# A change to a kernel

A Trainium2 kernel in raw Bass. Each change is traced through the code before it is run; then its result is given, and at the end why.

## The inputs

The reference program's inputs, by name, type and shape:

~~~text
x: float32 [16, 512, 128]
adj: float32 [512, 512]
L0_gnn_alpha_train: float32 [512]
L0_gnn_w: float32 [128, 128]
L0_gnn_d: float32 [128]
L0_gnn_fc_in_w: float32 [128, 128]
L0_gnn_fc_in_b: float32 [128]
L1_gnn_W1: float32 [128, 128]
L1_gnn_b1: float32 [128]
L1_gnn_W2: float32 [128, 128]
L1_gnn_b2: float32 [128]
~~~

## The kernel

This version passes the check below. Parts that the changes do not touch are left out, as marked.

~~~python
import math
import numpy as np
import concourse.bass as bass
from concourse import mybir
from contextlib import ExitStack
F32 = mybir.dt.float32
ALU = mybir.AluOpType
ACT = mybir.ActivationFunctionType
AX = mybir.AxisListType
P = 128
N = 512
T = N // P
D = 128
B = 16
C = B * D
# ... lines 16 to 22 stand in the diff
EPS = 2.0 ** -24
LN_EPS = 1e-5
TINY = 1e-34
BIG = 1024.0
# ... lines 27 to 36 left out
INV = 7
def shape_constants():
# ... lines 39 to 42 left out
    sib = np.zeros((P, INV, P))
# ... lines 44 to 46 left out
    return {
        "c_ident": np.concatenate([np.eye(P), np.eye(P)[:, :1]], 1),
        "c_before": (c < k).reshape(P, T * N),
        "c_notafter": (BIG * (c <= k)).reshape(P, T * N),
# ... lines 51 to 58 stand in the diff
    }
class Chain:
    def __init__(self, eng, sem):
        self.eng, self.sem, self.n = eng, sem, 0
# ... lines 63 to 65 left out
    def post(self, ins):
        ins.then_inc(self.sem, 1)
        self.n += 1
    def sync(self):
        self.eng.wait_ge(self.sem, self.n)
# ... lines 71 to 73 left out
    def wait(self, number):
        self.eng.wait_ge(self.sem, number)
    def restart(self):
        self.sync()
        self.eng.sem_clear(self.sem)
        self.n = 0
# ... lines 80 to 82 left out
def wide(ap, n):
    return ap.unsqueeze(2).broadcast_to([ap.shape[0], ap.shape[1], n])
def eig_gnn(nc, x, adj, alpha, w, d, fcw, fcb, W1, b1, W2, b2, consts, out, stop=99):
    ctx = ExitStack()
    with ctx:
        def sb(name, shape):
            return ctx.enter_context(nc.sbuf_tensor(name, shape, F32))
        def sem(name):
            return ctx.enter_context(nc.semaphore(name))
        ps = [ctx.enter_context(nc.psum_tensor(f"ps{i}", [P, N], F32)) for i in range(8)]
        ident = sb("ident", [P, P + 1])
# ... lines 94 to 101 stand in the diff
        before = sb("before", [P, T, N])
        notafter = sb("notafter", [P, T, N])
        ones = sb("ones", [P, P])
# ... lines 105 to 123 left out
        AsT = sb("AsT", [P, T, N])
        UR = sb("UR", [P, 2 * T * N])
        U = UR[:, 0:T * N].rearrange("p (t n) -> p t n", t=T)
        m3 = UR[:, T * N:2 * T * N].rearrange("p (t n) -> p t n", t=T)
        pairs = UR[:, :].rearrange("p (t n s) -> p t n s", t=T, s=2)
# ... lines 129 to 135 stand in the diff
        small = sb("small", [P, 64])
        eye = sb("eye", [P, 2, N // 2])
        Vt = sb("Vt", [P, T, N])
        lam = sb("lam", [P, T])
        junk = sb("junk", [P, N])
# ... lines 141 to 146 left out
        masks_loaded = sem("masks_loaded")
# ... lines 148 to 167 left out
        unit_cleared = sem("unit_cleared")
# ... lines 169 to 183 left out
        s_ready = sem("s_ready")
        panel_ready = sem("panel_ready")
# ... lines 186 to 192 stand in the diff
        tridiagonal_ready = sem("tridiagonal_ready")
        pool_chain = sem("pool_chain")
        vt_zeroed = sem("vt_zeroed")
        merge_chain = sem("merge_chain")
# ... lines 197 to 214 left out
        x_normalised = sem("x_normalised")
        iota_loaded = sem("iota_loaded")
        gram_ready = sem("gram_ready")
        triangles_ready = sem("triangles_ready")
# ... lines 219 to 252 left out
        permutation_ready = sem("permutation_ready")
        sorted_rows_ready = sem("sorted_rows_ready")
# ... lines 255 to 268 left out
        new_vectors_stored = sem("new_vectors_stored")
        BF16 = mybir.dt.bfloat16
        lanes = sb("lanes", [P, 48, T])
        split = ctx.enter_context(nc.sbuf_tensor("split", [P, 4, 2 * T], BF16))
        blocks = sb("blocks", [P, 6, T])
# ... lines 274 to 277 left out
        flat_of = lambda m: m.rearrange("p t n -> p (t n)")
        spare = h[:, 1, T * N // 2:T * N]
        place = 0
        sel, low, nac = [], [], []
        for kind in (sel, low, nac):
# ... lines 283 to 296 stand in the diff
        GROUPS = B // 4
        lnu = AsT[:, 0, 0:6 * GROUPS * T * 4].rearrange("p (q u b) -> p q u b", q=6, b=4)
# ... lines 299 to 304 left out
        couplings4 = base4[:, len(LEVELS):2 * len(LEVELS), :]
        by_group = lambda v: v.rearrange("p (a b) -> p a b", a=T)
        reflectors_t = AsT
        WN, WNt, WB, WBt = (by_group(AsT[:, i, :]) for i in range(T))
        WX, WXt = by_group(leafsel[:, :]), by_group(eye[:, :, :].rearrange("p a b -> p (a b)"))
# ... lines 310 to 321 left out
        NOTE = small[:, 23:24]
# ... lines 323 to 327 left out
        scratch = [junk[:, :], eye[:, :, :].rearrange("p a b -> p (a b)"), leafsel[:, :], iota[:, :]]
# ... lines 329 to 379 left out
        Mrow, AH = before, notafter
# ... lines 381 to 391 left out
        def _(sp):
            sp.dma_start(m1[:, :, :], adj.rearrange("(j p) n -> p j n", p=P)).then_inc(adj_loaded, 16)
            sp.dma_start(ident[:, :], consts["c_ident"]).then_inc(tables_loaded, 16)
            sp.dma_start(lower[:, :], consts["c_lower"]).then_inc(tables_loaded, 16)
            sp.dma_start(al4[:, :], alpha.rearrange("(j p) -> p j", p=P), allow_slow_non_contiguous=True).then_inc(alpha_loaded, 16)
            for dst, src in ((dcol, d), (b1col, b1), (fcbcol, fcb)):
                sp.dma_start(dst[:, :], src.rearrange("(p o) -> p o", o=1)).then_inc(weights_loaded, 16)
            sp.dma_start(b2_r[:, :], b2.partition_broadcast(P)).then_inc(weights_loaded, 16)
            for dst, src in ((wmat, w), (fcw_s, fcw), (W1s, W1), (W2s, W2)):
                sp.dma_start(dst[:, :], src).then_inc(weights_loaded, 16)
# ... lines 402 to 404 left out
            for dst, name in ((base4[:, :, :], "c_base"), (own[:, :, :], "c_own")):
                sp.dma_start(dst, consts[name].rearrange("p (a b) -> p a b", a=dst.shape[1])).then_inc(masks_loaded, 16)
            sp.dma_start(upper[:, :], consts["c_upper"]).then_inc(masks_loaded, 16)
# ... lines 408 to 418 stand in the diff
                sp.wait_ge(result_ready, 4 * (u + 1))
                sp.dma_start(out[4 * grp:4 * grp + 4, m * P:(m + 1) * P, :].rearrange("b p d -> p b d"),
                             xs[:, m, cols].rearrange("p (b d) -> p b d", b=4)).then_inc(result_written, 16)
            sp.wait_ge(result_written, 16 * GROUPS * T)
        @block.tensor
        def _(pe):
# ... lines 425 to 586 left out
            for k in range(N - 1):
# ... lines 588 to 668 left out
                if n_on > 1:
                    pe.wait_ge(y_ready, k + 1)
                    nc.tensor.matmul(ps[3][:, 8:10], ones[:, :], CY, start=True, stop=True).then_inc(cy_ready, 1)
# ... lines 672 to 677 left out
                    next(state, None)
# ... lines 679 to 700 stand in the diff
                        pe.wait_ge(wbw_stored, s)
# ... lines 702 to 739 left out
            def coupling_rows(li):
                b = LEVELS[li]
                pe.wait_ge(couplings_z_ready, li + 1)
                if b < P:
                    nw = T * b
# ... lines 745 to 747 left out
                else:
                    spread(ps[0], lam)
                    spread(ps[1], lanes[:, 0, :]).then_inc(z_rows_ready, 1)
            products = reflector_products()
            for li, b in enumerate(LEVELS):
                final = b == N
                packed = b < P
# ... lines 755 to 770 stand in the diff
                            last = nc.tensor.matmul(ps[0][:, win], split[:, 3, j:j + 1].broadcast_to([P, P]), perm16[:, j, win],
                                                    start=(j == js[0]), stop=(j == js[-1]))
                    last.then_inc(sorted_rows_ready, 1)
                    for half in range(2):
                        for w0, wl, js in windows(b):
                            win = slice(w0, w0 + wl)
                            for part in range(NPART):
                                for j in js:
                                    last = nc.tensor.matmul(
                                        ps[2 + half][:, win],
                                        split[:, part, half * T + j:half * T + j + 1].broadcast_to([P, P]),
# ... lines 782 to 792 stand in the diff
                    js = range(win.start // P, win.stop // P)
# ... lines 794 to 815 left out
                if not final:
# ... lines 817 to 819 left out
                    else:
                        for w0, wl, js in windows(b):
                            win = slice(w0, w0 + wl)
                            for r in js:
# ... lines 824 to 829 stand in the diff
                            if stored:
# ... lines 831 to 852 left out
            def back(u):
# ... lines 854 to 858 left out
                for j in range(T):
# ... lines 860 to 866 stand in the diff
                    if n >= 2:
# ... lines 868 to 898 left out
        def _(pool):
# ... lines 900 to 940 left out
            for k in range(N - 1):
# ... lines 942 to 946 left out
                ts(GT, XN, 0.0, None, ALU.is_gt).then_inc(signs_ready, 1)
                if k < N - 2:
# ... lines 949 to 953 left out
                    tt(BETAQ, erow[:, k:k + 1], RQ, ALU.mult).then_inc(bq_ready, 1)
# ... lines 955 to 957 left out
                if k % PANEL == PANEL - 1:
                    z.restart()
# ... lines 960 to 974 stand in the diff
                    pool.wait_ge(bw_ready, s)
                z.post(tt(WB, WN, couple, ALU.mult))
                tt(WBt, WNt, couple, ALU.mult).then_inc(couplings_ready, 1)
# ... lines 978 to 985 left out
        def _(act):
            act.wait_ge(alpha_loaded, 16)
            nc.scalar.activation(c4[:, 13, :], al4[:, :], ACT.Exp, scale=-1.0).then_inc(gate_exp_ready, 1)
            act.wait_ge(degrees_ready, 1)
            nc.scalar.activation(c4[:, 9, :], c4[:, 8, :], ACT.Sqrt).then_inc(degree_roots_ready, 1)
# ... lines 991 to 1101 left out
            for k in range(N - 1):
# ... lines 1103 to 1127 left out
                if not final:
# ... lines 1129 to 1151 left out
                    nc.scalar.activation(pairs[:, tp, k, 0:1], ident[:, pp:pp + 1], ACT.Identity, scale=U1,
                                         bias=pairs[:, tp, k, 0:1]).then_inc(u_ready, 1)
# ... lines 1154 to 1158 left out
                if stage:
                    kb, step, index, t0, n0 = stage
# ... lines 1161 to 1167 left out
                pass
            if stop <= 2:
# ... lines 1170 to 1175 stand in the diff
                    nc.scalar.activation(WX1, ps[5][:, :], ACT.Copy, scale=-1.0)
                    nc.scalar.activation(WX2, ps[6][:, :], ACT.Copy, scale=-1.0).then_inc(bw_stored, 1)
# ... lines 1178 to 1182 left out
                for grp in range(T):
# ... lines 1184 to 1188 left out
                    nc.scalar.activation(WX2, ps[6][:, :], ACT.Copy, scale=-1.0).then_inc(wuv_stored, 1)
                    yield
                    act.wait_ge(uwuv_ready, grp + 1)
                    for j in range(grp, T):
# ... lines 1193 to 1198 stand in the diff
                used = slice(1, min(T * b, N) + 1)
                nc.scalar.activation(rows[9][:, used], rows[4][:, used], ACT.Sqrt).then_inc(z_roots_ready, 1)
# ... lines 1201 to 1205 left out
                for n in range(NEWTON + 1):
                    act.wait_ge(discriminant_ready, li * (NEWTON + 1) + n + 1)
# ... lines 1208 to 1213 stand in the diff
                for i in range(T):
                    win = window(b, i)
# ... lines 1216 to 1223 stand in the diff
                last.then_inc(new_vectors_stored, 1)
            if stop <= 4:
                return
            def unit_squares(u):
                grp, m, cols = back_unit(u)
                act.wait_ge(means_ready, u + 1)
                for i in range(4):
                    mine = slice(m * C + grp * N + i * D, m * C + grp * N + (i + 1) * D)
                    nc.scalar.activation(m1w[:, m * N + i * D:m * N + (i + 1) * D], hT[:, mine], ACT.Square, bias=lnu[:, 1, u, i:i + 1],
                                         accum_out=lnu[:, 2, u, i:i + 1]).then_inc(unit_squares_ready, 1)
            def unit_deviation(u):
                act.wait_ge(unit_variances_ready, u + 1)
                nc.scalar.activation(lnu[:, 4, u, :], lnu[:, 3, u, :], ACT.Sqrt).then_inc(unit_deviations_ready, 1)
# ... lines 1237 to 1255 left out
        def _(dve):
# ... lines 1257 to 1467 left out
            nc.vector.memset(small[:, 61:62], LN_EPS).then_inc(eps_ready, 1)
            for k in range(N - 1):
# ... lines 1470 to 1479 left out
                    ts(na4, a4, -1.0, None, ALU.mult).then_inc(gate_ready, 1)
                householder(k)
# ... lines 1482 to 1507 stand in the diff
                g(nc.vector.tensor_reduce(dst, scratch, AX.X, ALU.add))
            def own_value(dst, src):
                for j in range(T):
# ... lines 1511 to 1566 stand in the diff
                    nw, z4 = T * b, L(0)
                    lanes_of = lambda i: own_rhs[:, i * nw:(i + 1) * nw].rearrange("p (t c) -> p t c", t=T)
                    table = sel[li].unsqueeze(1).broadcast_to([P, T, b])
# ... lines 1570 to 1580 stand in the diff
            for li, b in enumerate(LEVELS):
                packed = b < P
                nw = T * b if packed else N
# ... lines 1584 to 1588 left out
                blk = lambda i: blocks[:, i, 0:nb]
                each = lambda r: r.rearrange("p (q t) -> p q t", t=b)
# ... lines 1591 to 1599 stand in the diff
                if packed:
                    cuts = ae2[:, cut].rearrange("p (t q) -> p t q", t=T)
# ... lines 1602 to 1634 left out
                else:
                    dve.wait_ge(late_tables_loaded, 16 * 2)
                    for j in range(T):
                        win = window(b, j)
                        g.post(ts(m2w[:, j, win], keyr[:, win], key4[:, j:j + 1], None, ALU.is_lt, ALU.add,
                                  accum_out=r1[:, j:j + 1]))
# ... lines 1641 to 1646 left out
                    for j in range(T):
# ... lines 1648 to 1677 stand in the diff
                g(tt(z2, zs, zs, ALU.mult))
                g(ts(z2, z2, TINY, None, ALU.max))
                zd = row(3)
                dve.wait_ge(sorted_rows_ready, 3 * li + 3)
# ... lines 1682 to 1729 left out
                if packed:
                    most, basis = slice(0, nw - 1), inv[:, 1, 0:nw]
                    g.post(tt(junk[:, 0:nw], ps[4][:, 0:nw], cc, ALU.mult))
                    g(tt(prod[:, most], ps[4][:, 1:nw], after_of(8)[:, most], ALU.mult))
# ... lines 1734 to 1740 stand in the diff
                        win = window(b, r)
                        most = slice(win.start, win.stop - 1)
# ... lines 1743 to 1747 left out
                nc.vector.tensor_copy(NOTE, ones[:, 0:1]).then_inc(basis_ready, 1)
# ... lines 1749 to 1910 left out
                for n in range(NEWTON):
                    secular(t4, gR, gL, True)
                    g(tt(q16, hi, lo, ALU.subtract))
                    g.post(stt(out=neg, in0=q16, scalar=SAFE, in1=neg, op0=ALU.mult, op1=ALU.mult))
# ... lines 1915 to 1920 stand in the diff
                g(tt(x1, t4, act4, ALU.mult))
# ... lines 1922 to 1924 left out
                vectors = weighted[0] if packed else None
# ... lines 1926 to 1936 left out
                ts(L(29), sum1, TINY, None, ALU.max).then_inc(square_lengths_ready, 1)
# ... lines 1938 to 1944 left out
                else:
                    for j in range(T):
                        win = window(b, j)
                        mine = slice(j * P, (j + 1) * P)
# ... lines 1949 to 1951 left out
                if b < N:
# ... lines 1953 to 1956 left out
                    else:
                        for j in range(T):
                            win = window(b, j)
                            g.post(stt(out=m2w[:, j, win], in0=m1[:, j, win], scalar=1.0, in1=ps[2][:, win],
                                       op0=ALU.mult, op1=ALU.mult, accum_out=z4[:, j:j + 1]))
# ... lines 1962 to 1968 stand in the diff
            def back_sums(u):
                grp, m, cols = back_unit(u)
                dve.wait_ge(back_ready, u + 1)
                for i in range(4):
                    mine = slice(grp * N + i * D, grp * N + (i + 1) * D)
                    stt(out=hT[:, m * C + mine.start:m * C + mine.stop], in0=ps[6 + u % 2][:, i * D:(i + 1) * D], scalar=1.0,
                        in1=xs[:, m, mine], op0=ALU.mult, op1=ALU.add, accum_out=lnu[:, 0, u, i:i + 1]).then_inc(back_stored, 1)
# ... lines 1976 to 1980 left out
            dve.wait_ge(x_normalised, T * B)
# ... lines 1982 to 2018 left out
def kernel(**inputs):
# ... lines 2020 to 2022 left out
    arrays, args, consts = {}, [], {}
    for name in _INS:
        a = np.ascontiguousarray(inputs[name])
        arrays[f"in_{name}"] = a
        args.append(nc.dram_tensor(f"in_{name}", a.shape, mybir.dt.from_np(a.dtype), kind="ExternalInput").ap())
# ... lines 2028 to 2030 left out
        consts[name] = nc.dram_tensor(name, a.shape, F32, kind="ExternalInput").ap()
# ... lines 2032 to 2035 left out
~~~

## The check

Each version is built for the chip and then run in the instruction-level simulator with its race detector on. The run must end, and the outputs must be finite and agree with the reference within bounds. A version can fail by a data race, a semaphore race, a deadlock, NaN or inf, wrong values, a read of memory that it has not written, or a refusal by the build. The simulator fills memory that was never written with NaN and refuses most reads of bytes that still belong to an earlier tile.

## Change 1, to the kernel above

~~~diff
--- before.py
+++ after.py
@@ -16,7 +16,7 @@
 STEPS = 8
 BINOMIAL = [[math.comb(n, i) for i in range(STEPS + 1)] for n in range(STEPS + 1)]
 DT = 1.0 / STEPS
-LEVELS = [2, 4, 8, 16, 32, 64, 128, 256, 512]
+LEVELS = [4, 8, 16, 32, 64, 128, 256, 512]
 PACKED = [b for b in LEVELS if b < P]
 PRODUCTS_FROM = 32
 NORMS_FROM = 292
@@ -51,8 +51,12 @@
         "c_iota": np.broadcast_to(np.arange(N)[None], (P, N)),
         "c_base": np.stack([(k[:, :, 0] // b) * b for b in LEVELS] +
                            [0.5 ** 0.5 * (k[:, :, 0] % b == b // 2 - 1) for b in LEVELS] +
-                           [0.5 ** 0.5 * (k[:, :, 0] % b == b // 2) for b in LEVELS], 1).reshape(P, 3 * len(LEVELS) * T),
-        "c_own": np.stack([(p[:, None] // b == q[None] // b) for b in PACKED], 1).reshape(P, len(PACKED) * P),
+                           [0.5 ** 0.5 * (k[:, :, 0] % b == b // 2) for b in LEVELS] +
+                           [k[:, :, 0] % 2 == 0], 1).reshape(P, (3 * len(LEVELS) + 1) * T),
+        "c_own": np.stack([(p[:, None] // b == q[None] // b) for b in PACKED + [2]], 1).reshape(P, (len(PACKED) + 1) * P),
+        "c_lanes": np.concatenate([p[:, None] % b == np.arange(b)[None] for b in PACKED] +
+                                  [np.arange(b)[None] < p[:, None] % b for b in PACKED] +
+                                  [BIG * (np.arange(b)[None] <= p[:, None] % b) for b in PACKED], 1),
         "c_sib": sib.reshape(P, INV * P),
         "c_upper": (q[None] > p[:, None]),
         "c_lower": (q[None] < p[:, None]),
@@ -94,8 +98,8 @@
         iota = sb("iota", [P, N])
         G = sb("G", [P, STEPS, P])
         leafsel = sb("leafsel", [P, N])
-        base4 = sb("base4", [P, 3 * len(LEVELS), T])
-        own = sb("own", [P, len(PACKED), P])
+        base4 = sb("base4", [P, 3 * len(LEVELS) + 1, T])
+        own = sb("own", [P, len(PACKED) + 1, P])
         sib = sb("sib", [P, INV, P])
         upper = sb("upper", [P, P])
         lower = sb("lower", [P, P])
@@ -129,7 +133,6 @@
         flat = UR[:, :].rearrange("p (t m) -> p t m", t=T)
         m1 = sb("m1", [P, T, N])
         m2 = sb("m2", [P, T, N])
-        drow = sb("drow", [P, N])
         erow = sb("erow", [P, N + 2])
         am = sb("am", [P, N + 8])
         qrow = sb("qrow", [P, N])
@@ -186,7 +189,18 @@
         panel_copied = sem("panel_copied")
         panel_added = sem("panel_added")
         diagonal_ready = sem("diagonal_ready")
-        diagonal_row_ready = sem("diagonal_row_ready")
+        pair_columns_ready = sem("pair_columns_ready")
+        pairs_swapped = sem("pairs_swapped")
+        pair_squares_ready = sem("pair_squares_ready")
+        pair_roots_ready = sem("pair_roots_ready")
+        pair_tangents_ready = sem("pair_tangents_ready")
+        pair_secants_ready = sem("pair_secants_ready")
+        pair_vectors_ready = sem("pair_vectors_ready")
+        scales_ready = sem("scales_ready")
+        scales_spread = sem("scales_spread")
+        lane_tables_loaded = sem("lane_tables_loaded")
+        gram_stored = sem("gram_stored")
+        gram_diagonal_ready = sem("gram_diagonal_ready")
         vectors_taken = sem("vectors_taken")
         vectors_packed = sem("vectors_packed")
         householder_chain = sem("householder_chain")
@@ -283,14 +297,10 @@
             for b in PACKED:
                 kind.append(spare[:, place:place + b])
                 place += b
-        own16 = [spare[:, place + li * P // 2:place + (li + 1) * P // 2].bitcast(BF16) for li in range(len(PACKED))]
-        place += len(PACKED) * P // 2
+        lane_tables = spare[:, 0:place]
         coupled_basis = spare[:, place:place + T * PACKED[-1]]
-        own_rhs = h[:, 3, 2 * N:2 * N + 2 * T * PACKED[-1]]
-        parts16 = h[:, 1, 0:T * N // 2].bitcast(BF16)
+        own_rhs = h[:, 3, 2 * N:2 * N + 3 * T * PACKED[-1]]
         m2w = h[:, 3, :].rearrange("p (t n) -> p t n", t=T)
-        U_row = h[:, 2, N:2 * N]
-        own_m = h[:, 2, 2 * N:2 * N + 3 * P].rearrange("p (a b) -> p a b", a=3)
         NPART = 3
         m1w = m1[:, :, :].rearrange("p t n -> p (t n)")
         lnr = hT[:, 4 * N:4 * N + 6 * T * B].rearrange("p (q i) -> p q i", q=6)
@@ -408,11 +418,14 @@
             sp.wait_ge(euler_stored, EULER_GROUPS)
             sp.dma_start(sib[:, :, :], consts["c_sib"].rearrange("p (a b) -> p a b", a=INV)).then_inc(masks_loaded, 16)
             sp.wait_ge(tridiagonal_ready, 1)
+            sp.wait_ge(x_normalised, T * B)
+            sp.dma_start(lane_tables, consts["c_lanes"]).then_inc(lane_tables_loaded, 16)
             sp.dma_start(iota[:, :], consts["c_iota"]).then_inc(iota_loaded, 16)
+            sp.wait_ge(diagonal_ready, 1)
             for dst, name in ((before[:, :, :], "c_before"), (notafter[:, :, :], "c_notafter")):
                 sp.dma_start(dst, consts[name].rearrange("p (a b) -> p a b", a=T)).then_inc(late_tables_loaded, 16)
             if stop <= 4:
-                sp.wait_ge(new_vectors_stored, len(LEVELS))
+                sp.wait_ge(new_vectors_stored, len(LEVELS) + 1)
                 return
             for u in range(GROUPS * T):
                 grp, m, cols = back_unit(u)
@@ -679,22 +692,25 @@
                 keep_clock(halves_of[k][2])
             for _ in state:
                 pass
-            pe.wait_ge(diagonal_ready, 1)
-            nc.tensor.matmul(ps[0][:, 0:1], ident[:, 0:1].broadcast_to([P, P]), small[:, 40:41], start=True, stop=True)
-            for j in range(T):
-                at = slice(max(j * P, 1), (j + 1) * P)
-                last = nc.tensor.matmul(ps[0][:, at], ones[:, :], junk[:, at], start=True, stop=True)
-            last.then_inc(diagonal_row_ready, 1)
             if stop <= 2:
                 return
-            pe.wait_ge(vectors_packed, 1)
-            for grp in range(T):
-                for j in range(T):
-                    last = nc.tensor.matmul(ps[7][:, grp * P:(grp + 1) * P], U[:, j, grp * P:(grp + 1) * P],
-                                            U[:, j, grp * P:(grp + 1) * P], start=(j == 0), stop=(j == T - 1))
-            last.then_inc(gram_ready, 1)
+            pe.wait_ge(masks_loaded, 16 * 4)
+            pe.wait_ge(pair_columns_ready, 1)
+            nc.tensor.matmul(ps[3][:, 0:T], sib[:, 0, :], lam[:, :], start=True, stop=True)
+            nc.tensor.matmul(ps[3][:, T:2 * T], sib[:, 0, :], couplings4[:, 0, :], start=True, stop=True).then_inc(pairs_swapped, 1)
+            pe.wait_ge(scales_ready, 1)
+            nc.tensor.matmul(ps[1][:, 0:P], small[:, 21:22].broadcast_to([P, P]), ident[:, 0:P],
+                             start=True, stop=True).then_inc(scales_spread, 1)
+            def reflector_gram():
+                pe.wait_ge(vectors_packed, T)
+                for grp in range(T):
+                    for j in range(T):
+                        last = nc.tensor.matmul(ps[7][:, grp * P:(grp + 1) * P], U[:, j, grp * P:(grp + 1) * P],
+                                                U[:, j, grp * P:(grp + 1) * P], start=(j == 0), stop=(j == T - 1))
+                last.then_inc(gram_ready, 1)
             def reflector_products():
                 one = ident[:, 0:P]
+                pe.wait_ge(triangles_ready, 2 * T)
                 for s in range(INV):
                     pe.wait_ge(couplings_ready, s + 1)
                     if s:
@@ -755,16 +771,13 @@
                 nw = T * b if packed else N
                 if li == 0:
                     coupling_rows(0)
-                pe.wait_ge(permutation_ready, li + 1)
                 if packed:
-                    part = lambda i: parts16[:, i * nw:(i + 1) * nw]
-                    nc.tensor.matmul(ps[0][:, 0:nw], own16[li], part(6), start=True, stop=True).then_inc(sorted_rows_ready, 1)
-                    for half in range(2):
-                        for i in range(NPART):
-                            last = nc.tensor.matmul(ps[2 + half][:, 0:nw], own16[li], part(half * NPART + i),
-                                                    start=(i == 0), stop=(i == NPART - 1))
-                        last.then_inc(sorted_rows_ready, 1)
+                    for i, bank in enumerate((ps[0], ps[2], ps[3])):
+                        pe.wait_ge(permutation_ready, 3 * li + i + 1)
+                        nc.tensor.matmul(bank[:, 0:nw], own[:, li, :], own_rhs[:, i * nw:(i + 1) * nw],
+                                         start=True, stop=True).then_inc(sorted_rows_ready, 1)
                 else:
+                    pe.wait_ge(permutation_ready, 3 * (li + 1))
                     for w0, wl, js in windows(b):
                         win = slice(w0, w0 + wl)
                         for j in js:
@@ -782,11 +795,10 @@
                                         perm16[:, j, win], start=(part == 0 and j == js[0]),
                                         stop=(part == NPART - 1 and j == js[-1]))
                         last.then_inc(sorted_rows_ready, 1)
-                if li:
-                    pe.wait_ge(new_vectors_stored, li)
+                pe.wait_ge(new_vectors_stored, li + 1)
                 for r in range(T):
                     if packed:
-                        last = nc.tensor.matmul(ps[4][:, r * b:(r + 1) * b], Vt[:, r, r * P:(r + 1) * P] if li else ident[:, 0:P],
+                        last = nc.tensor.matmul(ps[4][:, r * b:(r + 1) * b], Vt[:, r, r * P:(r + 1) * P],
                                                 flat_of(m1[:, :, :])[:, r * b:(r + 1) * b], start=True, stop=True)
                         continue
                     win = window(b, r)
@@ -824,6 +836,8 @@
                                 last = nc.tensor.matmul(ps[2][:, win], couplings4[:, li + 1, r:r + 1].broadcast_to([P, P]), m2[:, r, win],
                                                         start=(r == js[0]), stop=(r == js[-1]))
                     last.then_inc(coupled_rows_ready, 1)
+                    if li == 0:
+                        reflector_gram()
                     if b >= PRODUCTS_FROM:
                         for _ in range(NEWTON + 1):
                             stored = next(products, None)
@@ -860,7 +874,7 @@
                     last = nc.tensor.matmul(ps[6 + u % 2][:, :], A[:, j, m * P:(m + 1) * P], h[:, j, cols],
                                             start=(j == 0), stop=(j == T - 1))
                 last.then_inc(back_ready, 1)
-            pe.wait_ge(new_vectors_stored, len(LEVELS))
+            pe.wait_ge(new_vectors_stored, len(LEVELS) + 1)
             pe.wait_ge(x_normalised, T * B)
             for n in range(B + 2):
                 if n < B:
@@ -960,15 +974,12 @@
             z.restart()
             if stop <= 2:
                 return
-            pool.wait_ge(tridiagonal_ready, 1)
-            pool.wait_ge(unit_cleared, 1)
-            z(nc.gpsimd.tensor_copy(Vt[:, :, :], pairs[:, :, :, 0]))
-            z.restart()
-            z(nc.gpsimd.tensor_copy(U, Vt[:, :, :]))
-            nc.gpsimd.memset(small[:, 60:61], 0.0).then_inc(vectors_packed, 1)
-            z.restart()
-            nc.gpsimd.memset(Vt[:, :, :], 0.0).then_inc(vt_zeroed, 1)
-            pool.wait_ge(triangles_ready, 1)
+            four = lambda m: m.unsqueeze(1).broadcast_to([P, T, P])
+            pool.wait_ge(masks_loaded, 16 * 4)
+            pool.wait_ge(gram_stored, 1)
+            z.post(tt(WN, WB, four(upper[:, :]), ALU.mult))
+            z(tt(WNt, WB, four(lower[:, :]), ALU.mult))
+            pool.wait_ge(gram_diagonal_ready, 1)
             for s in range(INV):
                 couple = sib[:, s:s + 1, :].broadcast_to([P, T, P])
                 if s:
@@ -1170,6 +1181,7 @@
                 return
             for _ in norms:
                 pass
+            L = lambda i: lanes[:, i, :]
             def reflector_copies():
                 for s in range(INV):
                     act.wait_ge(bw_ready, s + 1)
@@ -1193,6 +1205,27 @@
                         last = nc.scalar.activation(reflectors_t[:, j, :], ps[4 + j][:, :], ACT.Copy)
                     last.then_inc(reflected, 1)
                     yield
+            act.wait_ge(tridiagonal_ready, 1)
+            act.wait_ge(unit_cleared, 1)
+            for j in range(T):
+                nc.scalar.activation(Vt[:, j, :], pairs[:, j, :, 0], ACT.Copy).then_inc(vectors_taken, 1)
+            act.wait_ge(vectors_taken, T)
+            act.wait_ge(diagonal_ready, 1)
+            for j in range(T):
+                nc.scalar.activation(U[:, j, :], Vt[:, j, :], ACT.Copy).then_inc(vectors_packed, 1)
+            act.wait_ge(pair_squares_ready, 1)
+            nc.scalar.activation(L(43), L(42), ACT.Sqrt).then_inc(pair_roots_ready, 1)
+            act.wait_ge(pair_tangents_ready, 1)
+            nc.scalar.activation(L(43), L(42), ACT.Sqrt, bias=ones[:, 0:1]).then_inc(pair_secants_ready, 1)
+            act.wait_ge(vectors_packed, T)
+            for j in range(T):
+                nc.scalar.activation(Vt[:, j, :].rearrange("p (a b) -> p a b", a=T),
+                                     ones[:, :].unsqueeze(1).broadcast_to([P, T, P]), ACT.Copy, scale=0.0).then_inc(vt_zeroed, 1)
+            act.wait_ge(vt_zeroed, T)
+            act.wait_ge(pair_vectors_ready, 1)
+            for j in range(T):
+                last = nc.scalar.activation(Vt[:, j, j * P:(j + 1) * P], flat_of(m2[:, :, :])[:, j * P:(j + 1) * P], ACT.Copy)
+            last.then_inc(new_vectors_stored, 1)
             copies = reflector_copies()
             for li, b in enumerate(LEVELS):
                 act.wait_ge(z_squares_ready, li + 1)
@@ -1208,6 +1241,17 @@
                     nc.scalar.activation(lanes[:, 43, :], lanes[:, 42, :], ACT.Sqrt).then_inc(discriminant_root_ready, 1)
                     if PRODUCTS_FROM <= b < N:
                         next(copies, None)
+                    if li == 0 and n == 2:
+                        act.wait_ge(gram_ready, 1)
+                        nc.scalar.activation(AsT[:, 2, :], ps[7][:, :],
+                                             ACT.Copy).then_inc(gram_stored, 1)
+                    if li == 1 and n == 0:
+                        act.wait_ge(gram_diagonal_ready, 1)
+                        for grp in range(T):
+                            nc.scalar.activation(WX[:, grp, :], ident[:, 0:P], ACT.Copy,
+                                                 scale=L(47)[:, grp:grp + 1]).then_inc(triangles_ready, 1)
+                            nc.scalar.activation(WXt[:, grp, :], ident[:, 0:P], ACT.Copy,
+                                                 scale=L(47)[:, grp:grp + 1]).then_inc(triangles_ready, 1)
                 act.wait_ge(square_lengths_ready, li + 1)
                 nc.scalar.activation(lanes[:, 30, :], lanes[:, 29, :], ACT.Sqrt).then_inc(lengths_ready, 1)
                 act.wait_ge(coefficients_transposed, li + 1)
@@ -1216,8 +1260,6 @@
                     last = nc.scalar.activation(A[:, i, win], ps[4 + i][:, win], ACT.Copy)
                 last.then_inc(coefficients_t_stored, 1)
                 act.wait_ge(new_vectors_ready, li + 1)
-                if li == 0:
-                    act.wait_ge(vt_zeroed, 1)
                 for j in range(T):
                     win = window(b, j)
                     last = nc.scalar.activation(Vt[:, j, win], ps[4 + j][:, win], ACT.Copy)
@@ -1482,26 +1524,45 @@
                 if k % PANEL == PANEL - 1:
                     h_.restart()
             next_reflected(N - 2)
-            h_.post(nc.vector.memset(erow[:, N - 1:N + 2], 0.0))
+            L = lambda i: lanes[:, i, :]
+            nc.vector.memset(erow[:, N - 1:N + 2], 0.0).then_inc(tridiagonal_ready, 1)
+            if stop <= 2:
+                return
+            d4, e4, ep4 = L(2), L(3), L(4)
+            spans = []
             for j in range(T):
                 first = max(j * P, 1)
                 at, diagonal = slice(first - 1, (j + 1) * P - 1), junk[:, first:(j + 1) * P]
-                h_(stt(out=diagonal, in0=pairs[:, j, at, 0], scalar=2.0, in1=pairs[:, j, at, 1], op0=ALU.mult, op1=ALU.mult))
-                h_(tt(diagonal, diagonal, AH[:, j, at], ALU.add))
-                h_.post(tt(diagonal, diagonal, ident[:, first - j * P:P], ALU.mult))
+                spans.append((at, diagonal, ident[:, first - j * P:P]))
+                h_.post(stt(out=diagonal, in0=pairs[:, j, at, 0], scalar=2.0, in1=pairs[:, j, at, 1], op0=ALU.mult, op1=ALU.mult))
+            has_products = h_.n
+            dve.wait_ge(tridiagonal_ready, 1)
+            for j in range(T):
+                mine = slice(j * P, (j + 1) * P)
+                h_.post(stt(out=scratch[2][:, mine], in0=erow[:, mine], scalar=1.0, in1=ident[:, 0:P],
+                            op0=ALU.mult, op1=ALU.mult, accum_out=e4[:, j:j + 1]))
+            h_.wait(has_products)
+            for j in range(T):
+                at, diagonal, own_place = spans[j]
+                h_.post(tt(diagonal, diagonal, AH[:, j, at], ALU.add))
+            has_diagonals = h_.n
+            for j in range(T):
+                at, diagonal, own_place = spans[j]
+                h_.post(stt(out=scratch[1][:, max(j * P, 1):(j + 1) * P], in0=erow[:, at], scalar=1.0, in1=own_place,
+                            op0=ALU.mult, op1=ALU.mult, accum_out=ep4[:, j:j + 1]))
+            h_.wait(has_diagonals)
+            for j in range(T):
+                at, diagonal, own_place = spans[j]
+                h_.post(stt(out=diagonal, in0=diagonal, scalar=1.0, in1=own_place, op0=ALU.mult, op1=ALU.mult,
+                            accum_out=d4[:, j:j + 1]))
             h_.sync()
-            nc.vector.tensor_copy(NOTE, ones[:, 0:1]).then_inc(diagonal_ready, 1)
-            dve.wait_ge(diagonal_row_ready, 1)
-            h_(nc.vector.tensor_copy(drow[:, :], ps[0][:, :]))
-            nc.vector.tensor_copy(NOTE, ones[:, 0:1]).then_inc(tridiagonal_ready, 1)
-            if stop <= 2:
-                return
+            stt(out=d4[:, 0:1], in0=ident[:, 0:1], scalar=small[:, 40:41], in1=d4[:, 0:1],
+                op0=ALU.mult, op1=ALU.add).then_inc(diagonal_ready, 1)
             def magnitude(out, x):
                 return nc.vector.scalar_tensor_tensor(out=out, in0=x, scalar=-1.0, in1=x, op0=ALU.mult, op1=ALU.max)
             g = Chain(dve, merge_chain)
             dve.wait_ge(x_normalised, T * B)
             dve.wait_ge(masks_loaded, 16 * 4)
-            L = lambda i: lanes[:, i, :]
             U32 = mybir.dt.uint32
             def taken_of(dst, rows_, table, scratch):
                 g(tt(scratch, rows_, table, ALU.mult))
@@ -1511,56 +1572,71 @@
                     g.post(stt(out=junk[:, j * P:(j + 1) * P], in0=src[:, j * P:(j + 1) * P], scalar=1.0,
                                in1=ident[:, 0:P], op0=ALU.mult, op1=ALU.mult, accum_out=dst[:, j:j + 1]))
                 g.sync()
-            sg, ae2, u = qrow, am[:, 0:N], U_row
+            ae2 = am[:, 0:N]
             ORG = small[:, 20:21]
-            g.post(ts(sg[:, :], erow[:, 0:N], 0.0, 2.0, ALU.is_ge, ALU.mult))
-            g(magnitude(ae2, erow[:, 0:N]))
-            g.post(nc.vector.tensor_reduce(small[:, 21:22], ae2, AX.X, ALU.max))
-            g.post(ts(junk[:, :], drow[:, :], 1.0, None, ALU.add))
-            g(ts(sg[:, :], sg[:, :], -1.0, None, ALU.add))
-            g.post(nc.vector.tensor_reduce(small[:, 22:23], junk[:, :], AX.X, ALU.max, apply_absolute_value=True))
-            dleaf = drow[:, :]
-            g(tt(dleaf[:, 0:N - 1], dleaf[:, 0:N - 1], ae2[:, 0:N - 1], ALU.subtract))
-            g(tt(dleaf[:, 1:N], dleaf[:, 1:N], ae2[:, 0:N - 1], ALU.subtract))
-            own_value(lam, dleaf)
-            g.post(ts(ae2, ae2, 2.0, None, ALU.mult))
-            g.post(nc.vector.memset(u[:, 0:1], 0.0))
-            g.post(tt(ORG, small[:, 21:22], small[:, 22:23], ALU.max))
-            g(nc.vector.tensor_copy(u[:, 1:N], sg[:, 0:N - 1]))
-            own_value(L(0), u)
-            signs4 = L(0).unsqueeze(1).broadcast_to([P, len(LEVELS), T])
-            g(tt(base4[:, 2 * len(LEVELS):, :], base4[:, 2 * len(LEVELS):, :], signs4, ALU.mult))
-            g(tt(couplings4, couplings4, base4[:, 2 * len(LEVELS):, :], ALU.add))
+            even4 = base4[:, 3 * len(LEVELS), :]
+            sided = base4[:, 2 * len(LEVELS):3 * len(LEVELS), :]
+            el4, er4, eu4, sg4, ab4, sq4, dl4, ad4, f4, rs4, tan4, et4, zt4 = (L(i) for i in range(5, 18))
+            g.post(magnitude(el4, e4))
+            g.post(magnitude(er4, ep4))
+            g.post(tt(eu4, e4, ep4, ALU.subtract))
+            g.post(ts(sg4, ep4, 0.0, 2.0, ALU.is_ge, ALU.mult))
+            dve.wait_ge(diagonal_ready, 1)
+            g(tt(lam[:, :], d4, el4, ALU.subtract))
+            g.post(tt(eu4, eu4, even4, ALU.mult))
+            g.post(ts(sg4, sg4, -1.0, None, ALU.add))
+            g(tt(lam[:, :], lam[:, :], er4, ALU.subtract))
+            g.post(tt(eu4, eu4, ep4, ALU.add))
+            g(tt(sided, sided, sg4.unsqueeze(1).broadcast_to([P, len(LEVELS), T]), ALU.mult))
+            tt(couplings4, couplings4, sided, ALU.add).then_inc(pair_columns_ready, 1)
+            g.post(magnitude(ab4, eu4))
+            g.post(stt(out=sq4, in0=eu4, scalar=4.0, in1=eu4, op0=ALU.mult, op1=ALU.mult))
+            g(ts(d4, d4, 1.0, None, ALU.add))
+            nc.vector.tensor_reduce(small[:, 21:22], lanes[:, 2:4, :].rearrange("p a t -> p (a t)"), AX.X, ALU.max,
+                                    apply_absolute_value=True).then_inc(scales_ready, 1)
+            dve.wait_ge(pairs_swapped, 1)
+            g(tt(dl4, ps[3][:, 0:T], lam[:, :], ALU.subtract))
+            g(tt(ad4, dl4, dl4, ALU.mult))
+            tt(L(42), ad4, sq4, ALU.add).then_inc(pair_squares_ready, 1)
+            g(stt(out=f4, in0=dl4, scalar=0.0, in1=even4, op0=ALU.is_equal, op1=ALU.mult))
+            g.post(magnitude(ad4, dl4))
+            g(stt(out=f4, in0=dl4, scalar=0.0, in1=f4, op0=ALU.is_gt, op1=ALU.add))
+            g.post(tt(lam[:, :], lam[:, :], ab4, ALU.add))
+            g(ts(f4, f4, 2.0, -1.0, ALU.mult, ALU.add))
+            g(stt(out=f4, in0=f4, scalar=2.0, in1=eu4, op0=ALU.mult, op1=ALU.mult))
+            dve.wait_ge(pair_roots_ready, 1)
+            g(tt(rs4, L(43), ad4, ALU.add))
+            g(ts(rs4, rs4, TINY, None, ALU.max))
+            g(nc.vector.reciprocal(rs4, rs4))
+            g(tt(tan4, f4, rs4, ALU.mult))
+            g(ts(tan4, tan4, -1.0, 1.0, ALU.max, ALU.min))
+            tt(L(42), tan4, tan4, ALU.mult).then_inc(pair_tangents_ready, 1)
+            pair_vectors = lanes[:, 18:20, :].rearrange("p a t -> p (a t)").rearrange("p (t c) -> p t c", c=2)
+            g.post(tt(et4, eu4, tan4, ALU.mult))
+            g.post(tt(zt4, ps[3][:, T:2 * T], tan4, ALU.mult))
+            g(stt(out=rs4, in0=tan4, scalar=1.0, in1=even4, op0=ALU.add, op1=ALU.mult))
+            g.post(tt(lam[:, :], lam[:, :], et4, ALU.subtract))
+            g.post(tt(zt4, couplings4[:, 0, :], zt4, ALU.subtract))
+            g.post(tt(pair_vectors[:, :, 0], rs4, tan4, ALU.subtract))
+            g.post(ts(pair_vectors[:, :, 1], rs4, -1.0, 1.0, ALU.mult, ALU.add))
+            dve.wait_ge(pair_secants_ready, 1)
+            g(nc.vector.reciprocal(ad4, L(43)))
+            g(tt(L(0), zt4, ad4, ALU.mult))
+            g.post(tt(pair_vectors, pair_vectors, wide(ad4, 2), ALU.mult))
             edges = hT[:, 0:15 * 540].rearrange("p (i x) -> p i x", x=540)
             g.post(nc.vector.memset(edges[:, :, 0:1], 0.0))
-            for li, b in enumerate(PACKED):
-                blocks_last = lambda m: m.rearrange("p (q c) -> p c q", c=b)
-                g.post(nc.vector.tensor_reduce(sel[li], blocks_last(ident[:, 0:P]), AX.X, ALU.add))
-                g.post(nc.vector.tensor_copy(own16[li], own[:, li, :]))
-                g(tt(junk[:, 0:P], lower[:, :], own[:, li, :], ALU.mult))
-                g(nc.vector.tensor_reduce(low[li], blocks_last(junk[:, 0:P]), AX.X, ALU.add))
-                g(tt(nac[li], low[li], sel[li], ALU.add))
-                g(ts(nac[li], nac[li], BIG, None, ALU.mult))
-            def triangles_begun():
-                dve.wait_ge(gram_ready, 1)
+            def gram_diagonal():
+                dve.wait_ge(gram_stored, 1)
                 for grp in range(T):
-                    g.post(stt(out=junk[:, grp * P:(grp + 1) * P], in0=ps[7][:, grp * P:(grp + 1) * P], scalar=1.0, in1=ident[:, 0:P],
+                    g.post(stt(out=junk[:, grp * P:(grp + 1) * P], in0=WB[:, grp, :], scalar=1.0, in1=ident[:, 0:P],
                                op0=ALU.mult, op1=ALU.mult, accum_out=dg4[:, grp:grp + 1]))
-                g.post(tt(WN, gram, four(upper[:, :]), ALU.mult))
-                g(tt(WNt, gram, four(lower[:, :]), ALU.mult))
-            def triangles_finished():
+                g.sync()
                 g(ts(iv4, dg4, 0.0, None, ALU.is_equal))
                 g(stt(out=iv4, in0=dg4, scalar=0.5, in1=iv4, op0=ALU.mult, op1=ALU.add))
-                g(nc.vector.reciprocal(iv4, iv4))
-                for grp in range(T):
-                    g.post(ts(WX[:, grp, :], ident[:, 0:P], iv4[:, grp:grp + 1], None, ALU.mult))
-                    g.post(ts(WXt[:, grp, :], ident[:, 0:P], iv4[:, grp:grp + 1], None, ALU.mult))
-                g.sync()
-                nc.vector.tensor_copy(small[:, 63:64], ones[:, 0:1]).then_inc(triangles_ready, 1)
-            four = lambda m: m.unsqueeze(1).broadcast_to([P, T, P])
-            gram = ps[7][:, :].rearrange("p (a b) -> p a b", a=T)
+                nc.vector.reciprocal(iv4, iv4).then_inc(gram_diagonal_ready, 1)
             dg4, iv4 = L(46), L(47)
             dve.wait_ge(iota_loaded, 16)
+            dve.wait_ge(lane_tables_loaded, 16)
             def couplings_out(li):
                 b = LEVELS[li]
                 if b < P:
@@ -1570,11 +1646,10 @@
                     g.post(tt(lanes_of(0), table, wide(lam[:, :], b), ALU.mult))
                     g(tt(lanes_of(1), table, wide(z4, b), ALU.mult))
                 nc.vector.tensor_copy(small[:, 62:63], ones[:, 0:1]).then_inc(couplings_z_ready, 1)
-            def spread_out(matrix, lanes_in):
+            def spread_out(matrix, lanes_in, li):
                 b = lanes_in.shape[2]
                 shape = [P, T, P // b, b]
-                li = LEVELS.index(b)
-                g(tt(matrix[:, 0:T * P].rearrange("p (t q c) -> p t q c", t=T, c=b), lanes_in.unsqueeze(2).broadcast_to(shape),
+                return (tt(matrix[:, 0:T * P].rearrange("p (t q c) -> p t q c", t=T, c=b), lanes_in.unsqueeze(2).broadcast_to(shape),
                      own[:, li, :].rearrange("p (q c) -> p q c", c=b).unsqueeze(1).broadcast_to(shape), ALU.mult))
             CHANGED = small[:, 28:29]
             changed = dve.alloc_register("changed")
@@ -1591,9 +1666,12 @@
                 in_lanes = lambda table: table.unsqueeze(1).broadcast_to([P, T, b])
                 z4 = L(0)
                 if li == 0:
-                    g(nc.vector.tensor_copy(z4, couplings4[:, 0, :]))
                     couplings_out(0)
-                    triangles_begun()
+                    spread_out(flat_of(m2[:, :, :]), pair_vectors, len(PACKED)).then_inc(pair_vectors_ready, 1)
+                    g(magnitude(ae2, erow[:, 0:N]))
+                    g(ts(ae2, ae2, 2.0, None, ALU.mult))
+                    dve.wait_ge(scales_spread, 1)
+                    g.post(nc.vector.tensor_reduce(ORG, ps[1][:, 0:P], AX.X, ALU.max))
                 g(nc.vector.memset(edges[:, :, nw + 1:nw + 2], 0.0))
                 g.post(nc.vector.memset(rows[7][:, nw + 1:nw + 2], 1.0))
                 rho4 = L(11)
@@ -1648,30 +1726,28 @@
                         win = window(b, j)
                         g.post(ts(m1[:, j, win], iota[:, win], pos4[:, j:j + 1], None, ALU.is_equal))
                         g.post(ts(perm16[:, j, win], iota[:, win], pos4[:, j:j + 1], None, ALU.is_equal))
-                zl, rest = lanes[:, 5:7, :].rearrange("p a t -> p (a t)"), lanes[:, 7:9, :].rearrange("p a t -> p (a t)")
-                g.post(nc.vector.tensor_copy(L(5), z4))
-                g(nc.vector.tensor_copy(L(6), lam[:, :]))
-                g(nc.vector.tensor_copy(split[:, 0, :], zl))
-                g(tt(rest, zl, split[:, 0, :], ALU.subtract))
-                g(nc.vector.tensor_copy(split[:, 1, :], rest))
-                g(tt(rest, rest, split[:, 1, :], ALU.subtract))
-                g.post(nc.vector.tensor_copy(split[:, 2, :], rest))
-                g(ts(split[:, 3, 0:T], key4, BIG / 2, None, ALU.is_ge))
                 if packed:
-                    for half in range(2):
-                        three = [P, NPART, T, b]
-                        g.post(tt(parts16[:, half * NPART * nw:(half + 1) * NPART * nw].rearrange("p (i t c) -> p i t c", i=NPART, t=T),
-                                  perm.unsqueeze(1).broadcast_to(three),
-                                  split[:, 0:NPART, half * T:(half + 1) * T].unsqueeze(3).broadcast_to(three), ALU.mult))
-                    g(tt(each(parts16[:, 2 * NPART * nw:(2 * NPART + 1) * nw]), perm, wide(split[:, 3, 0:T], b), ALU.mult))
-                nc.vector.tensor_copy(NOTE, ones[:, 0:1]).then_inc(permutation_ready, 1)
-                if li == 0:
-                    triangles_finished()
+                    part = lambda i: each(own_rhs[:, i * nw:(i + 1) * nw])
+                    g(ts(L(7), key4, BIG / 2, None, ALU.is_ge))
+                    tt(part(0), perm, wide(L(7), b), ALU.mult).then_inc(permutation_ready, 1)
+                    tt(part(1), perm, wide(z4, b), ALU.mult).then_inc(permutation_ready, 1)
+                    tt(part(2), perm, wide(lam[:, :], b), ALU.mult).then_inc(permutation_ready, 1)
+                else:
+                    zl, rest = lanes[:, 5:7, :].rearrange("p a t -> p (a t)"), lanes[:, 7:9, :].rearrange("p a t -> p (a t)")
+                    g.post(nc.vector.tensor_copy(L(5), z4))
+                    g(nc.vector.tensor_copy(L(6), lam[:, :]))
+                    g(nc.vector.tensor_copy(split[:, 0, :], zl))
+                    g(tt(rest, zl, split[:, 0, :], ALU.subtract))
+                    g(nc.vector.tensor_copy(split[:, 1, :], rest))
+                    g(tt(rest, rest, split[:, 1, :], ALU.subtract))
+                    g.post(nc.vector.tensor_copy(split[:, 2, :], rest))
+                    g(ts(split[:, 3, 0:T], key4, BIG / 2, None, ALU.is_ge))
+                    nc.vector.tensor_copy(NOTE, ones[:, 0:1]).then_inc(permutation_ready, 3)
                 dve.wait_ge(sorted_rows_ready, 3 * li + 1)
                 zs, ds, z2, zz, w, fl, cc, pv, tau = (row(i) for i in (0, 1, 2, 4, 5, 6, 7, 8, 9))
                 t1, t2, dp, rz, kp = (row(i) for i in (10, 11, 12, 13, 14))
-                g(ts(kp, ps[0][:, 0:nw], 0.5, None, ALU.is_lt))
-                g(nc.vector.tensor_copy(pv, kp))
+                g.post(ts(kp, ps[0][:, 0:nw], 0.5, None, ALU.is_lt))
+                g(ts(pv, ps[0][:, 0:nw], 0.5, None, ALU.is_lt))
                 g(nc.vector.memset(pv[:, 0::b], 0.0))
                 dve.wait_ge(sorted_rows_ready, 3 * li + 2)
                 g(nc.vector.tensor_copy(zs, ps[2][:, 0:nw]))
@@ -1734,7 +1810,7 @@
                     g(nc.vector.tensor_tensor_scan(scan[:, 0:nw], nss, junk[:, 0:nw], 0.0, ALU.mult, ALU.add))
                     g(tt(basis, scan[:, 0:nw], after_of(7), ALU.mult))
                     g(tt(basis[:, most], basis[:, most], prod[:, most], ALU.subtract))
-                    spread_out(flat_of(m2[:, :, :]), each(basis))
+                    g(spread_out(flat_of(m2[:, :, :]), each(basis), li))
                     g(tt(each(coupled_basis[:, 0:nw]), each(basis), wide(couplings4[:, li + 1, :], b), ALU.mult))
                 else:
                     for r in range(T):
@@ -1915,6 +1991,8 @@
                     g(stt(out=npos, in0=q16, scalar=SAFE, in1=npos, op0=ALU.mult, op1=ALU.mult))
                     g.post(tt(cut_h, hi, neg, ALU.subtract))
                     g.post(tt(cut_l, lo, npos, ALU.add))
+                    if li == 0 and n == 3:
+                        gram_diagonal()
                     moved(t4, roots_so_far + n + 2)
                     g(tt(x1, x1, cut_h, ALU.min))
                     g(tt(t4, x1, cut_l, ALU.max))
@@ -1962,7 +2040,7 @@
                         g.sync()
                     couplings_out(li + 1)
                 if packed:
-                    spread_out(flat_of(m1[:, :, :]), vectors)
+                    g(spread_out(flat_of(m1[:, :, :]), vectors, li))
                 nc.vector.tensor_copy(NOTE, ones[:, 0:1]).then_inc(coefficients_ready, 1)
             if stop <= 4:
                 return
~~~

### Trace

1. The hunks in the diff's order:
- `LEVELS` loses 2 (8 levels, `PACKED` = 4..64).
- `c_base` gains an even row, `c_own` keeps block size 2, now as its last mask, and `c_lanes` is new.
- `base4` is [P,25,T] and `own` is [P,6,P]; `drow` is removed.
- Semaphores are added for pairs, scales, lane tables and gram.
- `own16`, `parts16`, `U_row` and `own_m` go; `own_rhs` is 3*T*64 wide.
- SP loads lane tables and moves the late tables behind `diagonal_ready`.
- PE does the pair swap in ps[3], the scale spread in ps[1], a deferred gram in ps[7], and sorted rows from `own_rhs`.
- Pool drops the vector copies and builds WN, WNt from WB.
- ACT takes over the copies to `Vt` and U, the roots, the zeroing, the gram store and WX, WXt.
- DVE computes d, e, ep by columns, rotates pairs in closed form, and runs `gram_diagonal`.

2. Tables. `place` is 3*(4+8+16+32+64) = 372, and `c_lanes` has the same 372 columns. The order sel, low, nac matches its three lists. For row p, sel is c == p%b, low is c < p%b, and nac is BIG*(c <= p%b), the values the removed reductions gave. `base4` has 3*8+1 = 25 rows, with `even4` at index 24. The size-2 mask is `own[:, 5, :]`, and `spread_out(..., len(PACKED))` uses 5. `own_rhs` spans 1024..1792 of 2048, in bounds.

3. Diagonal columns. The products are posted, then `h_.wait(has_products)` precedes the AH addition, `h_.wait(has_diagonals)` precedes the masked sums, and `h_.sync()` precedes the final `stt` on `d4[:, 0:1]`. The erow reads follow `dve.wait_ge(tridiagonal_ready, 1)`, which the memset increments. Each read after write has a wait here. AH is overwritten by DMA only after `sp.wait_ge(diagonal_ready, 1)`, which follows the AH reads.

4. Vectors. ACT copies `pairs` to `Vt`, waits `vectors_taken` T and `diagonal_ready`, then writes U over the same bytes. DVE has finished its pair reads by then. The zeroing of `Vt` waits `vectors_packed` T, and block writes wait `vt_zeroed` T. The order holds.

5. First DVE steps of the merge. `g.post(magnitude(el4, e4))` makes the chain count 1. Posts to `er4`, `eu4` and `sg4` take it to 4. Then come `dve.wait_ge(diagonal_ready, 1)` and `g(tt(lam[:, :], d4, el4, ALU.subtract))`. Does anything order the write of `el4` before this read? `post` only increments; `sync` is the wait. The body of `Chain.__call__` is left out, but its argument instruction has already been issued when the call begins, so no wait inside it can stand before that instruction.

6. Could `diagonal_ready` serve? It is incremented by the `stt` on `d4[:, 0:1]`, issued before `magnitude(el4, ...)`. Its value 1 says nothing about `el4`. No `g.sync()` stands between. The Trainium skill's VectorE page says the DRAIN does not make a same-engine read after write safe. It also says that one intervening DVE op removed the stale read in measurement, and three stand here, so silicon might give right data. The ordering edge is nonetheless absent, and a race detector judges edges. Step 3 shows waits kept even where several ops intervene. By contrast `er4` is read after the sync of that `g(...)`, so it is ordered.

7. Pair swap. PE waits `pair_columns_ready` 1, reads `lam` and `couplings4[:, 0, :]`, and writes ps[3] columns 0:4 and 4:8. These are two complete single-matmul groups, so clearing bits loses nothing. DVE changes `lam` again only after `pairs_swapped`. `sib` index 0 is built on lines left out.

8. Scale spread. PE writes ps[1][:, 0:128] and increments `scales_spread`. In level 0 DVE runs `couplings_out(0)`, which increments `couplings_z_ready`, and only later reads `ps[1][:, 0:P]` into `ORG`. Meanwhile `coupling_rows(0)` needs only `couplings_z_ready` 1 before it writes its banks. The wide branch uses ps[0] and ps[1]; the packed one, lines 745 to 747, is left out. If it also writes ps[1] (nw = 16 columns), that write is unordered with the `ORG` read and would also be a bank conflict. This is a second likely race, dependent on unseen lines.

9. Pair vectors. `spread_out` into `m2` increments `pair_vectors_ready`; the multiply of `pair_vectors` by `ad4` is posted earlier and covered by the `g(...)` in `couplings_out(0)`. ACT copies `m2` into `Vt` and increments `new_vectors_stored` to 1. PE waits li+1, and DVE's next shown `m2` write needs ps[4], so it follows ACT's read.

10. Sorted rows. `permutation_ready` gets 3 per level, one per part or by an increment of 3. PE waits 3*li+i+1, and for wide levels 3*(li+1): 18 at li 5, 24 at li 7. The counts agree. ps[0], ps[2] and ps[3] each hold one part.

11. Gram. PE issues it after the coupled rows of level 0. ACT stores it in WB at n == 2, and DVE reads WB at n == 3 and increments `gram_diagonal_ready`. Pool overwrites WB only after that. ACT's eight `triangles_ready` increments meet PE's wait for 2*T = 8. `NEWTON` is on a line left out; with more than 3 rounds no cycle appears. ps[7] is reused only after `coefficients_ready`, behind DVE's wait on `gram_stored`.

12. Weighing. The missing edge on `el4` is present on every schedule, and is met before level 0 starts. The ps[1] overlap comes later and rests partly on unseen lines. Both are accesses to one memory with nothing ordering them. The semaphore counts and tables balance. The forecast is that the race detector reports a data race, first at the read of `el4`.

Verdict before the run: it fails with a data race (chance of passing: 24 in 100).

### Result

The version failed with a data race.

~~~text
RaceCondition: Single-core race (core 0)
READ(lanes) without proper synchronization with prior op WRITE(lanes) which is DVE instruction #13024, but this READ is only synchronized with DVE instructions through #13023.
Prior Instruction I-57516 : DVE TensorScalarPtr wait:S[masks_loaded]>=64 out=[dt.float32@lanes_set+20:[[192, 128], [1, 4]]] in=[dt.float32@lanes_set+12:[[192, 128], [1, 4]], -1, dt.float32@lanes_set+12:[[192, 128], [1, 4]]] op0=AluOpType.mult reverse0=False op1=AluOpType.max reverse1=False apply_transpose=False is_tensor_scalar_addr=False is_scalar_tensor_tensor=True is_tensor_tensor_scan=False negate_second_output=False  update:S[merge_chain]++1
Current Instruction I-57521 : DVE TensorTensor wait:S[diagonal_ready]>=1 out=[dt.float32@lam_set:[[4, 128], [1, 4]]] in=[dt.float32@lanes_set+8:[[192, 128], [1, 4]], dt.float32@lanes_set+20:[[192, 128], [1, 4]]] op=AluOpType.subtract  update:S[merge_chain]++1
~~~

## Trying a fix

Step 5 found it: I-57516 (#13024) writes `el4`, `lanes` offset 20, from `e4` at 12; I-57521 reads it. `g.sync()` supplies the missing edge. Step 8's likely `ps[1]` overlap lacks an edge too, so `ORG` is read before `couplings_out(0)`.

~~~diff
--- before.py
+++ after.py
@@ -1583,4 +1583,5 @@
             g.post(ts(sg4, ep4, 0.0, 2.0, ALU.is_ge, ALU.mult))
             dve.wait_ge(diagonal_ready, 1)
+            g.sync()
             g(tt(lam[:, :], d4, el4, ALU.subtract))
             g.post(tt(eu4, eu4, even4, ALU.mult))
@@ -1667,10 +1668,10 @@
                 z4 = L(0)
                 if li == 0:
+                    dve.wait_ge(scales_spread, 1)
+                    g.post(nc.vector.tensor_reduce(ORG, ps[1][:, 0:P], AX.X, ALU.max))
                     couplings_out(0)
                     spread_out(flat_of(m2[:, :, :]), pair_vectors, len(PACKED)).then_inc(pair_vectors_ready, 1)
                     g(magnitude(ae2, erow[:, 0:N]))
                     g(ts(ae2, ae2, 2.0, None, ALU.mult))
-                    dve.wait_ge(scales_spread, 1)
-                    g.post(nc.vector.tensor_reduce(ORG, ps[1][:, 0:P], AX.X, ALU.max))
                 g(nc.vector.memset(edges[:, :, nw + 1:nw + 2], 0.0))
                 g.post(nc.vector.memset(rows[7][:, nw + 1:nw + 2], 1.0))
~~~

The sync waits for all four posts, so `el4` has landed before it is read. The earlier `ORG` read is covered by the syncs inside `couplings_out(0)`, before `couplings_z_ready` lets PE go on. `scales_spread` needs nothing issued later, so no cycle appears, and no semaphore total or space changes. The remaining risk is another fault of this large change, in left-out lines, that the first message hid. A pass is more likely than not. Chance of passing: 77 in 100.

The patched version failed with a data race.

~~~text
RaceCondition: Single-core race (core 0)
WRITE(lanes) without proper synchronization with prior op WRITE(lanes) which is DVE instruction #13402, but this WRITE is only synchronized with DVE instructions through #13400.
Prior Instruction I-58196 : DVE TensorTensor out=[dt.float32@lanes_set+184:[[192, 128], [1, 4]]] in=[dt.float32@lanes_set+80:[[192, 128], [1, 4]], dt.float32@lanes_set+124:[[192, 128], [1, 4]]] op=AluOpType.add  update:S[merge_chain]++1
[cut]
~~~

### A second try, on top of the first

The first race is gone; a fault it hid now shows. I-58196, DVE #13402, adds offsets 80 and 124 into 184, which is row 184/4 = 46 of `lanes`. It matches the posted `cut_l` addition; #13400 is covered, leaving the `cut_h` and `cut_l` posts open. The current instruction is cut off; it is likely the first `stt` of `gram_diagonal()`, which the change calls there at li 0, n 3, with `dg4` in `L(46)`. A wait would only hide the clash: `dg4` would still replace `cut_l` before `ALU.max` reads it. `iv4` in `L(47)` must also outlive more rounds until ACT reads it at li 1; whether left-out lines use that row is not printed. Separate storage for both cures clobber and race; the removed `drow` leaves room.

~~~diff
--- before.py
+++ after.py
@@ -136,4 +136,5 @@
         erow = sb("erow", [P, N + 2])
         am = sb("am", [P, N + 8])
+        gram_lanes = sb("gram_lanes", [P, 2, T])
         qrow = sb("qrow", [P, N])
         small = sb("small", [P, 64])
@@ -1250,7 +1251,7 @@
                         for grp in range(T):
                             nc.scalar.activation(WX[:, grp, :], ident[:, 0:P], ACT.Copy,
-                                                 scale=L(47)[:, grp:grp + 1]).then_inc(triangles_ready, 1)
+                                                 scale=gram_lanes[:, 1, grp:grp + 1]).then_inc(triangles_ready, 1)
                             nc.scalar.activation(WXt[:, grp, :], ident[:, 0:P], ACT.Copy,
-                                                 scale=L(47)[:, grp:grp + 1]).then_inc(triangles_ready, 1)
+                                                 scale=gram_lanes[:, 1, grp:grp + 1]).then_inc(triangles_ready, 1)
                 act.wait_ge(square_lengths_ready, li + 1)
                 nc.scalar.activation(lanes[:, 30, :], lanes[:, 29, :], ACT.Sqrt).then_inc(lengths_ready, 1)
@@ -1636,5 +1637,5 @@
                 g(stt(out=iv4, in0=dg4, scalar=0.5, in1=iv4, op0=ALU.mult, op1=ALU.add))
                 nc.vector.reciprocal(iv4, iv4).then_inc(gram_diagonal_ready, 1)
-            dg4, iv4 = L(46), L(47)
+            dg4, iv4 = gram_lanes[:, 0, :], gram_lanes[:, 1, :]
             dve.wait_ge(iota_loaded, 16)
             dve.wait_ge(lane_tables_loaded, 16)
~~~

The gram sums and reciprocals no longer share a byte with `cut_l` or any other row of `lanes`, and ACT reads them after `gram_diagonal_ready`. The new tensor takes 8 floats per partition where `drow` gave back 512, so space holds. No semaphore count changes. What remains is `junk`, which `gram_diagonal` overwrites between rounds and which left-out lines may keep live, and any fault further on. A pass is more likely than not. Chance of passing: 72 in 100.

The patched version passed the check.

The run passed, so both reported races are cured by real edges and by separate storage; it was not run on a chip. The `ORG` move, a guess at left-out packed lines, was not tested alone. That `cut_l` is row 46 is an inference that the run supports. Whether `iv4` had to leave `L(47)` stays unproven; `junk` as used by `gram_diagonal()` raised no fault.

## Why change 1 failed

The first message gives the first rule: even on one engine, a read needs a wait or an explicit drain, issued before it, that covers the write. Before the change, `g(magnitude(ae2, erow[:, 0:N]))` waited before `ae2` was read.

The second fault is one of lifetime: a scratch row may be lent only while no other value in it is still to be read. The old code filled `dg4` and `iv4` in `triangles_begun()` and `triangles_finished()`, both before the Newton rounds of level 0. The change moved that work between the `cut_l` post and its use in `g(tt(t4, x1, cut_l, ALU.max))`, and kept the rows.

On a chip the read of `el4` is likely right. The Trainium skill's VectorE page says the DRAIN does not make such a read safe, but that one intervening DVE op removed the measured stale reads, and three stand here. That measurement used other operands. The second fault differs: if `cut_l` is row 46, its bound is lost whatever the timing.

The trace in hindsight. The forecast was right. Step 5 decided it, and step 6 correctly excluded `diagonal_ready` as cover. The result settles the doubt about whether the checker demands the edge despite three intervening ops.

Step 11 followed the gram through its semaphores and banks but did not ask what else lives in `L(46)` and `L(47)` during the Newton rounds, so the second race was missed. The printed lines show the call placed between the `cut_l` post and its use, but the row of `cut_l` is on a left-out line; only the second message gave its offset.

Step 8's suspicion on ps[1] rested on left-out packed lines. The patched version reads `ORG` before `couplings_out(0)`, and no run got past the first race with the old order, so whether that order would have failed is open. Steps 7 and 11 also lean on unseen lines, for the contents of `sib`, the value of `NEWTON` and the reuse of ps[7].

To carry over. When DVE steps are rewritten from waiting calls to `post`, check for each read that a wait issued before it covers the last write of each operand; a wait on another semaphore whose increment was issued before that write does not, nor does the sync inside the reading `g(...)`. The second message shows that the checker asks the same of a write over bytes that an earlier instruction wrote. When a block of work is moved, check also that its scratch rows hold no live value at the new place.
